# A change to a kernel

A Trainium2 kernel in raw Bass. Each change is traced through the code before it is run; then its result is given, and at the end why.

## The inputs

The reference program's inputs, by name, type and shape:

~~~text
x: float32 [64, 64, 1024]
cond_128: float32 [64, 128]
fside_S_0: float32 [64]
L0_cond_W0: float32 [128, 128]
L0_cond_b0: float32 [128]
L0_cond_W1: float32 [128, 128]
L0_cond_b1: float32 [128]
L0_cond_W2: float32 [128, 8]
L0_cond_b2: float32 [8]
L0_cond_weight: float32 [8, 64, 64, 1]
L0_cond_bias_k: float32 [8, 64]
L0_ffn_weight: float32 [1024, 1024]
L0_ffn_bias: float32 [1024]
L1_cond_weight: float32 [64, 16, 9]
L1_cond_c_weight: float32 [64, 128]
L1_ffn_W_q: int32 [1024, 1024]
L1_ffn_scale: float16 [1024, 8]
L1_ffn_zero: float16 [1024, 8]
L1_ffn_bias: float16 [1024]
~~~

## The kernel

This version passes the check below. Parts that the changes do not touch are left out, as marked.

~~~python
import concourse.bass as bass
from concourse import mybir
from contextlib import ExitStack
def adaln_ffn_kernel(nc, x, cond, fside, cw0, cb0, cw1, cb1, cw2, cb2, cwk, cbk,
                     f0w, f0b, convw, ctxw, f1q, f1s, f1z, f1b, out):
    fp32, bf16, fp16 = mybir.dt.float32, mybir.dt.bfloat16, mybir.dt.float16
    i32, i16 = mybir.dt.int32, mybir.dt.int16
    ALU, ACT, AX = mybir.AluOpType, mybir.ActivationFunctionType, mybir.AxisListType
    B, C, L = x.shape
    P = 128
    T = B * C // P
    NB = P // C
    K = cwk.shape[0]
    D = cond.shape[1]
    CG, TAPS = convw.shape[1], convw.shape[2]
    G = C // CG
    R8 = P // CG
    S = L // R8
    PAD = TAPS // 2
    KT = L // P
    NG = f1s.shape[1]
    H = 512
    Q4 = H // 2
    BG = NB * G
    SW = S + 2
# ... lines 26 to 31 left out
    with ctx:
        def sb(name, shape, dt):
            return ctx.enter_context(nc.sbuf_tensor(name, shape, dt))
        def sem(name):
            return ctx.enter_context(nc.semaphore(name))
        split_d = nc.dram_tensor("split_rows", (2, P, R8 * SW * 2), fp16, kind="Internal").ap()
        Y = sb("Y", [P, T * L], fp32)
# ... lines 39 to 47 left out
        def slot(n, k=1):
            return Y[:, n * L:(n + k) * L]
        def slot_dyn(t):
            return Y[:, bass.ds(t * L, L)]
        def mix_src(m, par, b):
            return pair[m][par * C:(par + 1) * C, :].rearrange("p (j t b) -> p b t j", t=T, b=NB)[:, b]
        def mix_dst(m, par, b):
            o = b * C + 32 * m + par
            return mixw[b * C:(b + 1) * C, :, o:o + 31:2]
        def held(eng, value):
            return value if isinstance(value, int) else eng.snap(value)
        def w0c(r):
            return fixed[:, (r % 2) * H:(r % 2 + 1) * H].bitcast(bf16)
        def w1i(n):
            return (slot(16 + n) if n < 5 else work[:, (n * L):(n + 1) * L]).bitcast(i32)
        def w1c(n):
            at = (8 * L, 7 * L, W0_SLOT, W0_SLOT, W0_SLOT + 1, 8 * L, 5 * L, 6 * L)[n]
            words = slot(at)[:, n % 2 * H:(n % 2 + 1) * H] if 2 <= n < 5 else work[:, at:at + H]
            return words.bitcast(fp16)
        mixw = work[:, 0:T * P].rearrange("p (t m) -> p t m", t=T)
        KP = 9 * K
        wkp9 = Y[0:KP, 20 * L:22 * L].bitcast(bf16)
        KC = C // K
        KF = C * C // KC
# ... lines 72 to 115 left out
        NS = 3 * TAPS
        NC = NS + 2
# ... lines 118 to 132 left out
        NGRP = len(groups)
# ... lines 134 to 146 left out
        pair = [ctx.enter_context(nc.psum_tensor(f"pair{n}", [P, 2 * H], fp32)) for n in range(4)]
        ps = [pair[n // 2][:, (n % 2) * H:(n % 2 + 1) * H] for n in range(8)]
        def turned_taps(q):
            return tapsf[:, q * H:(q + 1) * H].rearrange("p (r f a) -> p f r a", r=R8 // 2, a=CG)
        def taps_part(e, q):
            return taps16[:, e, :, :, 4 * q:4 * q + 4].rearrange("p h g r a -> p (h g) r a")
# ... lines 153 to 245 left out
        def turn_at(kind, n):
            return turn_order.index((kind, n))
        def split_row(g):
            return split[g * CG:(g + 1) * CG].rearrange("p r s e -> p (r s e)")
        def conv_row(g):
            return convin[:, g].rearrange("p s e -> p (s e)")
# ... lines 252 to 256 left out
            def load_mixing(t):
                sp.dma_start(slot(t), x_t[t]).then_inc(ld_x[t], 16)
            def load_w0(r):
                sp.dma_start(w0f[:, r, :], f0_rows[:, r, :]).then_inc(ld_w0[r], 16)
            def load_w1(n):
                sp.dma_start(w1i(n), f1q[n * P:(n + 1) * P, :]).then_inc(ld_f1[n], 16)
# ... lines 263 to 308 left out
            def load_x(t, n):
                sp.dma_start(slot_dyn(t), x_t[t]).then_inc(ld_x2[n], 16)
            def store(t):
                sp.wait_ge(res_done, 2 * t + 2)
                sp.wait_ge(x_step, 4)
                sp.dma_start(out_t[t], slot_dyn(t)).then_inc(stored, 16)
            def turn_q(t, n):
                sp.wait_ge(q_done, t - 2)
                sp.wait_ge(x_step, 4)
                load_x(t, n)
                sp.dma_start_transpose(out=qT[n], in_=qn[n]).then_inc(qT_in[n], 16)
            def turn(t, n, conv_read):
                both, back = held(sp, 2 * t + 2), held(sp, 16 * t - 16)
                if conv_read is not None:
                    conv_read = held(sp, conv_read)
                sp.wait_ge(lo_done, both)
                sp.dma_start(split_d[n], split.rearrange("p r s e -> p (r s e)")).then_inc(split_out, 16)
                sp.wait_ge(split_out, back)
                if conv_read is not None:
                    sp.wait_ge(conv_done, conv_read)
                sp.dma_start(convin.rearrange("p g s e -> p g (s e)"),
                             split_d[n].rearrange("(g c) (r f) -> (c r) g f", g=BG, r=R8)).then_inc(split_in, 16)
# ... lines 331 to 333 left out
            def move(t):
                sp.wait_ge(lo_done, 2 * t + 2)
                for b in range(NB):
                    if t:
                        sp.wait_ge(conv_done, b + 1)
                    for g in (b * G, b * G + 1):
                        sp.dma_start(conv_row(g), split_row(g)).then_inc(moved_sp[b], 16)
# ... lines 341 to 350 left out
            def phase2(t, n, more):
                store(t - 3)
                turn(t, n, 2 * t)
                if more:
                    turn_q(t + 2, n)
# ... lines 356 to 402 left out
            def times_w1(n):
                pool.wait_ge(zs_ev, 1)
                pool.wait_ge(w1_less, n + 1)
                nc.gpsimd.tensor_tensor(grp(w1c(n)), grp(w1c(n)), wide(scale_of(n)), ALU.mult).then_inc(w1d, 1)
            def round_w0(r):
                if r >= 2:
                    pool.wait_ge(wT_mm, turn_at("w0", r - 2) + 1)
                pool.wait_ge(w_chain, 3 * r + 3)
                nc.gpsimd.tensor_tensor(w0c(r), w0f[:, r, :], wz[r % 2], ALU.subtract).then_inc(w0q, 1)
# ... lines 412 to 488 left out
            def keep_mixed(t):
                for h in range(2 if t == T - 1 else 1):
                    c = slice(h * H, (h + 1) * H) if t == T - 1 else slice(0, L)
                    act.wait_ge(mixed, t + 1 + h)
                    nc.scalar.activation(slot(t)[:, c], pair[t % 2][:, c], ACT.Identity, bias=aggcol[:, t:t + 1])\
                        .then_inc(mixed_ev, 1)
            def keep_turned(dst, dt, at):
                act.wait_ge(wT_mm, at + 1)
                pb = ps[4 + at % 2][:, :].bitcast(dt).rearrange("p (k q) -> p k q", k=KT)
                nc.scalar.copy(dst, pb).then_inc(wT_ev, 1)
            def keep_w0(r):
                keep_turned(f0T[:, :, r * P:(r + 1) * P], bf16, turn_at("w0", r))
            def keep_w1(n):
                keep_turned(f1T[:, :, n * P:(n + 1) * P], fp16, turn_at("w1", n))
            def scale_w0(r):
                if r >= 2:
                    act.wait_ge(w0q, r - 1)
                nc.scalar.activation(wz[r % 2], w0f[:, r, :], ACT.Copy, scale=w_mul).then_inc(w0v, 1)
            def scaled(t, n=None):
                if n is None:
                    act.wait_ge(first_q, 6)
                else:
                    act.wait_ge(q_done, t - 3)
                nc.scalar.activation(expo[1 if n is None else n], slot_dyn(t), ACT.Copy, scale=x_wide).then_inc(wide_done, 1)
                nc.scalar.activation(slot_dyn(t), slot_dyn(t), ACT.Copy, scale=x_mul).then_inc(v_done, 1)
            def first_scaled(t):
                for h in range(2):
                    c = slice(h * H, (h + 1) * H)
                    act.wait_ge(x_step, 2)
                    if t == 0:
                        act.wait_ge(first_wide, h + 1)
                    nc.scalar.activation(slot(t)[:, c], slot(t)[:, c], ACT.Copy, scale=x_mul).then_inc(first_v, 1)
            def keep_first_q(t, h):
                pb = ps[(6 if t == 2 else 4) + h][:, 0:H // 2].bitcast(bf16).rearrange("p (k m) -> p k m", k=KT // 2)
                act.wait_ge(q_turned, 2 * t + h + 1)
                if t == 2:
                    act.wait_ge(f0_done, 2)
                nc.scalar.copy(qT[t % 2][:, 4 * h:4 * h + 4, :], pb).then_inc(qT_in[t % 2], 8)
# ... lines 527 to 539 left out
            def first_hi(h):
                act.wait_ge(x1_done, h + 1)
                s = slice(h * S // 2, (h + 1) * S // 2)
                v = slot(0).rearrange("p (s u r) -> p u r s", u=2, r=R8 // 2)
                nc.scalar.copy(skewed[:, :, :, s, 0], v[:, :, :, s]).then_inc(hi_done, 1)
            def yhi(t, n):
                for b in range(NB):
                    act.wait_ge(conv_done, 2 * t + b + 1)
                    nc.scalar.copy(y1s[n][:, 0, :, b * C:(b + 1) * C].rearrange("p r (g a) -> p g r a", g=G),
                                   ps[4 + b][:, :].rearrange("p (g r a) -> p g r a", g=G, r=R8)).then_inc(yhi_done, 1)
            def keep_sums(h):
                act.wait_ge(shifted_mm, h + 1)
                nc.scalar.copy(shifted[0:NS, h * H:(h + 1) * H], ps[h][0:NS, :]).then_inc(shifted_ev, 1)
            def keep_fixed(h):
                c = slice(h * H, (h + 1) * H)
                act.wait_ge(fixed_mm, h + 1)
                nc.scalar.copy(fixed[:, c], ps[2 + h][:, :]).then_inc(fixed_ev, 1)
                act.wait_ge(wsum_mm, h + 1)
                nc.scalar.copy(wsum[:, c], ps[6 + h][:, :]).then_inc(fixed_ev, 1)
# ... lines 559 to 608 left out
            def loop_step(t, n):
                scaled(t + 2, n)
                hi(t)
                yhi(t - 1, 1 - n)
# ... lines 613 to 622 left out
        def round_offset(dve, src, z, mul, step, n0):
            nc.vector.tensor_scalar(z.bitcast(i16), z.bitcast(i16), 0x7F80, 0x0040,
                                    ALU.bitwise_and, ALU.bitwise_or).then_inc(step, 1)
            dve.wait_ge(step, n0 + 1)
            nc.vector.tensor_scalar(z, z, 1.5 * 2.0 ** -6, FP8_STEP, ALU.max, ALU.mult).then_inc(step, 1)
            dve.wait_ge(step, n0 + 2)
            nc.vector.scalar_tensor_tensor(out=src, in0=src, scalar=mul, in1=z, op0=ALU.mult, op1=ALU.add)\
                .then_inc(step, 1)
        @block.vector
        def _(dve):
            def clear_mixw(n):
                nc.vector.memset(mixw[:, n * R8:(n + 1) * R8, :], 0.0).then_inc(mixw_zero, 1)
# ... lines 635 to 644 left out
            def largest_w0(r):
                dve.wait_ge(ld_w0[r], 16)
                nc.vector.tensor_reduce(w_rows[:, r:r + 1], w0f[:, r, :], AX.X, ALU.max,
                                        apply_absolute_value=True).then_inc(w_red, 1)
# ... lines 649 to 665 left out
            def scales(inv, mul, src, step):
                nc.vector.tensor_scalar(inv, src, 1e-12, 1.0 / FP8_MAX, ALU.max, ALU.mult).then_inc(step, 1)
                dve.wait_ge(step, 1)
                nc.vector.reciprocal(mul, inv).then_inc(step, 1)
                dve.wait_ge(step, 2)
            def place_last():
                dve.wait_ge(mixw_zero, 4)
                dve.wait_ge(mix_mm, 2)
                for b in range(NB):
                    ev = nc.vector.tensor_copy(mix_dst(1, 1, b), mix_src(1, 1, b))
                ev.then_inc(placed_dve, 1)
            def largest_mixed(n):
                t, k = groups[n]
                if t < T - 1:
                    dve.wait_ge(mixed_ev, t + k)
                    part = slot(t, k)
                else:
                    dve.wait_ge(mixed_ev, T + k)
                    part = slot(t)[:, k * H:(k + 1) * H]
                nc.vector.tensor_reduce(stat[:, n:n + 1], part, AX.X, ALU.max,
                                        apply_absolute_value=True).then_inc(mixed_red, 1)
            def less_w1(n):
                dve.wait_ge(zs_ev, 1)
                dve.wait_ge(ld_f1[n], 16)
                if 2 <= n < 5:
                    dve.wait_ge(w0q, n // 4 + 1)
                if n == 5:
                    dve.wait_ge(wT_mm, turn_at("w1", 0) + 1)
                if n >= 6:
                    dve.wait_ge(w1_less, n)
                grp = lambda a: a.rearrange("p (g k) -> p g k", g=NG)
                zero = zero_of(n).unsqueeze(2).to_broadcast([P, NG, L // NG])
                nc.vector.tensor_tensor(grp(w1c(n)), grp(w1i(n)), zero, ALU.subtract).then_inc(w1_less, 1)
# ... lines 699 to 763 left out
            def offset(t, n):
                dve.wait_ge(wide_done, t - 2)
                z = expo[n].bitcast(i16)
                nc.vector.tensor_scalar(z, z, 0x7F80, 0x0040, ALU.bitwise_and, ALU.bitwise_or).then_inc(q_step, 1)
                dve.wait_ge(q_step, 2 * t - 5)
                dve.wait_ge(v_done, t - 2)
                nc.vector.scalar_tensor_tensor(out=slot_dyn(t), in0=expo[n], scalar=FP8_LEAST, in1=slot_dyn(t),
                                               op0=ALU.max, op1=ALU.add).then_inc(q_step, 1)
            def quantise(t, n, ge):
                dve.wait_ge(qT_in[n], ge)
                dve.wait_ge(q_step, 2 * t - 4)
                nc.vector.scalar_tensor_tensor(out=qn[n], in0=expo[n], scalar=FP8_LEAST, in1=slot_dyn(t), op0=ALU.max,
                                               op1=ALU.subtract).then_inc(q_done, 1)
            def residual0(t, n, ge, hs=(0, 1)):
                dve.wait_ge(ld_x2[n], ge)
                for h in hs:
                    dve.wait_ge(f0_done, 2 * t + h + 1)
                    v = Y[:, bass.ds(t * L + h * H, H)]
                    nc.vector.scalar_tensor_tensor(out=v, in0=ps[h][:, :], scalar=acc_neg, in1=v, op0=ALU.mult,
                                                   op1=ALU.add).then_inc(x1_done, 1)
            def first_lo(h):
                dve.wait_ge(hi_done, h + 1)
                s = slice(h * S // 2, (h + 1) * S // 2)
                v = slot(0).rearrange("p (s u r) -> p u r s", u=2, r=R8 // 2)
                nc.vector.tensor_tensor(skewed[:, :, :, s, 1], v[:, :, :, s], skewed[:, :, :, s, 0], ALU.subtract)\
                    .then_inc(lo_done, 1)
            def lo(t):
                v = slot_dyn(t).rearrange("p (s r) -> p r s", r=R8)
                for h in range(2):
                    dve.wait_ge(hi_done, 2 * t + h + 1)
                    r = slice(4 * h, 4 * h + 4)
                    s = slice(h, h + S)
                    nc.vector.tensor_tensor(split[:, r, s, 1], v[:, r, :], split[:, r, s, 0], ALU.subtract)\
                        .then_inc(lo_done, 1)
            def ylo(t, n):
                for b in range(NB):
                    dve.wait_ge(yhi_done, 2 * t + b + 1)
                    part = lambda e: y1s[n][:, e, :, b * C:(b + 1) * C].rearrange("p r (g a) -> p g r a", g=G)
                    nc.vector.tensor_tensor(part(1), ps[4 + b][:, :].rearrange("p (g r a) -> p g r a", g=G, r=R8),
                                            part(0), ALU.subtract).then_inc(ylo_done, 1)
            def residual1(t, h):
                dve.wait_ge(f1_done, 2 * t + h + 1)
                v = Y[:, bass.ds(t * L + h * H, H)]
                nc.vector.tensor_tensor(v, ps[2 + h][:, :], v, ALU.add).then_inc(res_done, 1)
            def seed(t, h, first=False):
                if not first:
                    dve.wait_ge(res_done, 2 * t - 1 + h)
                c = slice(h * H, (h + 1) * H)
                nc.vector.scalar_tensor_tensor(out=ps[2 + h][:, :], in0=wsum[:, c], scalar=ctxcol[:, bass.ds(t, 1)],
                                               in1=fixed[:, c], op0=ALU.mult, op1=ALU.add).then_inc(seeded, 1)
# ... lines 814 to 841 left out
            def step(t, n, ge, more=True):
                residual1(t - 3, 1)
                if more:
                    offset(t + 1, 1 - n)
                    quantise(t + 1, 1 - n, ge if n else ge - 16)
                seed(t - 2, 1)
                residual0(t, n, ge)
                lo(t)
                residual1(t - 2, 0)
                ylo(t - 1, 1 - n)
                seed(t - 1, 0)
# ... lines 853 to 876 left out
        def _(pe):
            mm = nc.tensor.matmul
            def keep_clock(n):
                for _ in range(n):
                    mm(ps[7][:, 0:P], ident_b, ident_b, start=True, stop=True)
            pe.wait_ge(ident_made, 1)
            pe.wait_ge(ld["emb"], 16)
            nc.tensor.transpose(ps[0][:, 0:B], emb, ident[0:B, 0:B]).then_inc(mlp_mm, 1)
            pe.wait_ge(ld["mw0"], 32)
            pe.wait_ge(ones_made, 1)
            mm(ps[1][:, 0:B], mb0, ones[0:1, 0:B], start=True, stop=False)
            pe.wait_ge(mlp_ev, 1)
            mm(ps[1][:, 0:B], mw0, embT, start=False, stop=True).then_inc(mlp_mm, 1)
            pe.wait_ge(ld["mw1"], 32)
            mm(ps[2][:, 0:B], mb1, ones[0:1, 0:B], start=True, stop=False)
            pe.wait_ge(mlp_ev, 2)
            mm(ps[2][:, 0:B], mw1, h0T, start=False, stop=True).then_inc(mlp_mm, 1)
            pe.wait_ge(ld["mw2"], 32)
            mm(ps[3][0:B, 0:K], ones[0:1, 0:B], rowb, start=True, stop=False)
            pe.wait_ge(mlp_ev, 3)
            mm(ps[3][0:B, 0:K], h1T, mw2, start=False, stop=True).then_inc(mlp_mm, 1)
            pe.wait_ge(ident_cast, 2)
            keep_clock(16)
            pe.wait_ge(att_parts, 4)
            nc.tensor.transpose(ps[1][:, :].bitcast(bf16)[0:KP, 0:B], attp9,
                                ident_b[0:B, 0:B]).then_inc(attp_mm, 1)
            pe.wait_ge(mlp_ev, 7)
            nc.tensor.transpose(ps[6][0:K, 256:320], att, ident[0:B, 0:B]).then_inc(mlp_mm, 1)
            keep_clock(12)
            pe.wait_ge(ld["wkp"], 96)
            pe.wait_ge(ld["wkl"], 48)
            pe.wait_ge(attp_ev, 1)
            for q in range(4):
                for j in range(8):
                    o2 = 8 * q + j
                    last = mm(ps[q][:, j * B:(j + 1) * B], wkp9[:, o2 * 2 * C:(o2 + 1) * 2 * C],
                              attpT, start=True, stop=True)
                if q % 2:
                    last.then_inc(mix_mm, 1)
            pe.wait_ge(taps_made, 3)
            for w in range(R8):
                last = nc.tensor.transpose(pair[2][:, w * P:(w + 1) * P], taps_rows[:, w].rearrange("p c r -> p (c r)"),
                                           ident[:, :])
            last.then_inc(taps_mm, 1)
            pe.wait_ge(ld["mbk"], 32)
            pe.wait_ge(mlp_ev, 8)
            mm(ps[6][:, 320:384], mbk2, attT, start=True, stop=True).then_inc(mlp_mm, 1)
            def mixed_tile(t):
                pe.wait_ge(ld_x[t], 16)
                if t >= 2:
                    pe.wait_ge(mixed_ev, t - 1)
                for h in range(2):
                    last = mm(ps[2 * (t % 2) + h][:, :], mixw[:, t, :], slot(t)[:, h * H:(h + 1) * H],
                              start=True, stop=True)
                    if h or t == T - 1:
                        last.then_inc(mixed, 1)
                    if t == 1 and h == 0:
                        pe.wait_ge(w_red, R8 + 2)
                        mm(ps[7][:, 128:129], ones, w_all, start=True, stop=True).then_inc(w_pe, 1)
            def turned(at, dt, src, idt):
                if at >= 2:
                    pe.wait_ge(wT_ev, at - 1)
                else:
                    pe.wait_ge(taps_ev, 1)
                pb = ps[4 + at % 2][:, :].bitcast(dt)
                for k in range(KT):
                    last = nc.tensor.transpose(pb[:, k * P:(k + 1) * P], src(k), idt)
                last.then_inc(wT_mm, 1)
            def turned0(r):
                pe.wait_ge(w0q, r + 1)
                turned(turn_at("w0", r), bf16, lambda k: w0c(r)[:, k * P:(k + 1) * P], ident_b)
            def turned1(n):
                pe.wait_ge(w1d, n + 1)
                turned(turn_at("w1", n), fp16, lambda k: w1c(n)[:, bass.ds(R8 - 1 - k, S, R8)], ident_h)
            keep_clock(10)
            pe.wait_ge(placed_act, 3)
            pe.wait_ge(placed_dve, 1)
            for t in range(T):
                mixed_tile(t)
                if t == 0:
                    pe.wait_ge(w_red, R8 + 1)
                    nc.tensor.transpose(ps[7][0:1, 0:P], w_part, ident[:, :]).then_inc(w_pe, 1)
                if t == 1:
                    pe.wait_ge(ident_cast, 3)
                    pe.wait_ge(agg_done, 2)
                    pe.wait_ge(ld["zs"], 32)
                    for z in range(2):
                        for g in range(NG):
                            o8 = (z * NG + g) * KT
                            last = nc.tensor.transpose(ps[6][:, 384:384 + P // 2].bitcast(fp16)[:, o8:o8 + KT],
                                                       zst[:, z, g::NG], ident_h[0:KT, 0:KT])
                    last.then_inc(zs_mm, 1)
                if t == 11:
                    pe.wait_ge(ld["ctw"], 32)
                    nc.tensor.transpose(ps[6][:, P:2 * P], ctw, ident[:, :]).then_inc(mlp_mm, 1)
                if t == 13:
                    pe.wait_ge(mlp_ev, 9)
                    mm(ps[6][:, 0:B], ctwT, embT, start=True, stop=True).then_inc(mlp_mm, 1)
                if t == 17:
                    pe.wait_ge(w_step, 2)
                    pe.wait_ge(tapsum_red, 2)
                    for k in range(2):
                        last = nc.tensor.transpose(ps[7][0:NC, H - (2 - k) * P:H - (1 - k) * P],
                                                   tapcols[:, k * NC:(k + 1) * NC], ident[:, :])
                    last.then_inc(tapsum_mm, 1)
                if t in turns0:
                    turned0(turns0[t])
                if t in turns1:
                    turned1(turns1[t])
            def turned_first_q(t, h):
                pb = ps[(6 if t == 2 else 4) + h][:, 0:H // 2].bitcast(bf16)
                pe.wait_ge(first_q, 2 * t + h + 1)
                if t == 1:
                    pe.wait_ge(qT_in[0], 8 * h + 8)
                if t == 2:
                    pe.wait_ge(fixed_ev, 2 * h + 2)
                for k in range(4):
                    at = (4 * h + k) * P
                    last = nc.tensor.transpose(pb[:, k * P:(k + 1) * P], qn[t % 2][:, at:at + P], ident_b)
                last.then_inc(q_turned, 1)
            def keep_clock_wide(n):
                for _ in range(n):
                    mm(ps[5][:, :], ident_b, f0T[:, 0, 0:H], start=True, stop=True)
            def first_ffn0_by_columns():
                for h in range(2):
                    pe.wait_ge(shifted_ev, h + 1)
                    for k in range(KT):
                        if h == 0 and k % 4 == 0:
                            pe.wait_ge(qT_in[0], 2 * k + 8)
                        last = mm(ps[h][:, :], qT[0][:, k, :], f0T[:, k, h * H:(h + 1) * H],
                                  start=(k == 0), stop=(k == KT - 1))
                    last.then_inc(f0_done, 1)
            def first_ffn0(t, n, before):
                for kh in range(2):
                    pe.wait_ge(qT_in[n], before + 8 * kh + 8)
                    for h in range(2):
                        if kh == 0:
                            if t:
                                pe.wait_ge(x1_done, 2 * t - 1 + h)
                            else:
                                pe.wait_ge(shifted_ev, h + 1)
                        for k in range(4 * kh, 4 * kh + 4):
                            last = mm(ps[h][:, :], qT[n][:, k, :], f0T[:, k, h * H:(h + 1) * H],
                                      start=(k == 0), stop=(k == KT - 1))
                        if kh:
                            last.then_inc(f0_done, 1)
            def ffn0(t, n, ge):
                pe.wait_ge(qT_in[n], ge)
                for h in range(2):
                    pe.wait_ge(x1_done, 2 * t - 1 + h)
                    for k in range(KT):
                        last = mm(ps[h][:, :], qT[n][:, k, :], f0T[:, k, h * H:(h + 1) * H],
                                  start=(k == 0), stop=(k == KT - 1))
                    last.then_inc(f0_done, 1)
            def conv(t, first=False):
                if not (isinstance(t, int) and t < 2):
                    pe.wait_ge(split_in, 16 * t - 16)
                for b in range(NB):
                    if isinstance(t, int) and t < 2:
                        pe.wait_ge(moved_sp[b], 32 * t + 32)
                        pe.wait_ge(moved_pool[b], 32 * t + 32)
                    if not first:
                        pe.wait_ge(ylo_done, 2 * t - 1 + b)
                    for g in range(G):
                        parts = [(xp, wp, h) for xp, wp in ((0, 0), (0, 1), (1, 0)) for h in range(2)]
                        for j, (xp, wp, h) in enumerate(parts):
                            last = mm(ps[4 + b][:, g * P:(g + 1) * P], convin[:, b * G + g, h:h + S, xp],
                                      taps16[:, wp, h, g].rearrange("p r a -> p (r a)"),
                                      start=(j == 0), stop=(j == len(parts) - 1))
                    last.then_inc(conv_done, 1)
            def ffn1(t, n, h):
                pe.wait_ge(ylo_done, 2 * t + 2)
                pe.wait_ge(seeded, 2 * t + 1 + h)
                for e in range(2):
                    for k in range(KT):
                        last = mm(ps[2 + h][:, :], y1s[n][:, e, k, :], f1T[:, k, h * H:(h + 1) * H],
                                  start=False, stop=(e == 1 and k == KT - 1), skip_group_check=True)
                last.then_inc(f1_done, 1)
            def weight_sums(h, ks):
                c = slice(h * H, (h + 1) * H)
                for k in ks:
                    last = mm(ps[h][0:NS, :], windowc[:, 3 * (R8 - 1 - k):3 * (R8 - 1 - k) + NS], f1T[:, k, c],
                              start=(k == 0), stop=(k == KT - 1))
                if ks[-1] == KT - 1:
                    last.then_inc(shifted_mm, 1)
            def fixed_part(h):
                pe.wait_ge(shifted_ev, h + 1)
                mm(ps[2 + h][:, :], combT[:, 0:P], shifted[:, h * H:(h + 1) * H], start=True, stop=True)\
                    .then_inc(fixed_mm, 1)
            def wsum_part(h):
                mm(ps[6 + h][:, :], combT[:, P:2 * P], shifted[:, h * H:(h + 1) * H], start=True, stop=True)\
                    .then_inc(wsum_mm, 1)
            pe.wait_ge(wT_ev, 2 * KT)
            pe.wait_ge(window_parts, 2)
            pe.wait_ge(windowp_ones, 1)
            pe.wait_ge(mixed_ev, T - 1)
            weight_sums(0, range(0, 5))
            pe.wait_ge(mixed_red, NGRP + 1)
            nc.tensor.transpose(ps[7][0:1, 0:P], part_max, ident[:, :]).then_inc(x_pe, 1)
            weight_sums(0, range(5, KT))
            pe.wait_ge(mixed_red, NGRP + 2)
            mm(ps[7][:, 128:129], ones, x_all, start=True, stop=True).then_inc(x_pe, 1)
            weight_sums(1, range(KT))
            pe.wait_ge(tapsum_made, 1)
            pe.wait_ge(ld["b0"], 32)
            pe.wait_ge(mixed_ev, T + 1)
            fixed_part(0)
            turned_first_q(0, 0)
            wsum_part(0)
            turned_first_q(0, 1)
            first_ffn0_by_columns()
            turned_first_q(1, 0)
            turned_first_q(1, 1)
            fixed_part(1)
            first_ffn0(1, 1, 0)
            pe.wait_ge(x_step, 4)
            wsum_part(1)
            turned_first_q(2, 0)
            keep_clock_wide(4)
            turned_first_q(2, 1)
            keep_clock_wide(6)
            pe.wait_ge(taps_split, 4)
            conv(0, True)
            first_ffn0(2, 0, 16)
            def step(t, n, ge, first=False):
                if not first:
                    ffn0(t, n, ge)
                ffn1(t - 2, n, 0)
                conv(t - 1)
                ffn1(t - 2, n, 1)
            step(2, 0, 32, True)
            step(3, 1, 32)
            with pe.Fori(4, T - 1, 2) as i:
                step(i, 0, 8 * i + 16)
                step(i + 1, 1, 8 * i + 16)
            ffn1(T - 2, 0, 0)
            conv(T - 1)
            ffn1(T - 2, 0, 1)
            ffn1(T - 1, 1, 0)
            for n in range(2):
                pe.wait_ge(seeded, 2 * T + n)
                for e in range(2):
                    for k in range(KT):
                        last = mm(ps[3 * (1 - n)][:, 0:Q4], y1s[1][:, e, k, :],
                                  f1T[:, k, H + n * Q4:H + (n + 1) * Q4],
                                  start=False, stop=(e == 1 and k == KT - 1), skip_group_check=True)
                last.then_inc(f1_done, 1)
_INS = ['x', 'cond_128', 'fside_S_0', 'L0_cond_W0', 'L0_cond_b0', 'L0_cond_W1', 'L0_cond_b1', 'L0_cond_W2',
        'L0_cond_b2', 'L0_cond_weight', 'L0_cond_bias_k', 'L0_ffn_weight', 'L0_ffn_bias', 'L1_cond_weight',
        'L1_cond_c_weight', 'L1_ffn_W_q', 'L1_ffn_scale', 'L1_ffn_zero', 'L1_ffn_bias']
def kernel(**inputs):
    import numpy as _np
    import concourse.bacc as _bacc
    from concourse import mybir as _mybir
    from concourse.bass_utils import run_bass_kernel_spmd as _run
    nc = _bacc.Bacc("TRN2", target_bir_lowering=False, num_devices=1)
    arrays, args = {}, []
    for name in _INS:
        a = _np.ascontiguousarray(inputs[name])
        arrays[f"in_{name}_dram"] = a
        args.append(nc.dram_tensor(f"in_{name}_dram", a.shape, _mybir.dt.from_np(a.dtype), kind="ExternalInput").ap())
    out = nc.dram_tensor("out_dram", inputs['x'].shape, _mybir.dt.float32, kind="ExternalOutput").ap()
    adaln_ffn_kernel(nc, *args, out)
    return _run(nc, [arrays], core_ids=[0]).results[0]["out_dram"]
~~~

## The check

Each version is built for the chip and then run in the instruction-level simulator with its race detector on. The run must end, and the outputs must be finite and agree with the reference within bounds. A version can fail by a data race, a semaphore race, a deadlock, NaN or inf, wrong values, a read of memory that it has not written, or a refusal by the build. The simulator fills memory that was never written with NaN and refuses most reads of bytes that still belong to an earlier tile.

## Change 1, to the kernel above

~~~diff
--- before.py
+++ after.py
@@ -1081,6 +1081,7 @@
             pe.wait_ge(ld["b0"], 32)
             pe.wait_ge(mixed_ev, T + 1)
             fixed_part(0)
+            keep_clock_wide(2)
             turned_first_q(0, 0)
             wsum_part(0)
             turned_first_q(0, 1)
~~~

### Trace

1. The diff has one hunk, in the PE stream. After `fixed_part(0)` and before `turned_first_q(0, 0)` it adds `keep_clock_wide(2)`. That is two matmuls `mm(ps[5][:, :], ident_b, f0T[:, 0, 0:H], start=True, stop=True)`. They write PSUM bank 5 (`pair[2][:, 512:1024]`) and read `ident_b` and `f0T`. No semaphore is touched.

2. Legality. The stationary operand `ident_b` is 128 by 128 bf16. The moving operand `f0T[:, 0, 0:H]` is 128 by 512 bf16. The output is 512 fp32 columns, exactly 2048 bytes, one bank. The Trainium skill's PSUM page allows one matmul output of up to one bank, so this is legal.

3. Are the bytes of `f0T[:, 0, 0:512]` written before the read? `keep_w0(r)` writes `f0T[:, :, r * P:(r + 1) * P]`. Columns 0..127 come from r=0, 128..255 from r=1, 256..383 from r=2 and 384..511 from r=3. Each copy ends in `.then_inc(wT_ev, 1)`. With L=1024 (pairs of H=512 halves) KT is 8, so there are 8 w0 turns and 8 w1 turns, 16 in all. PE passes `pe.wait_ge(wT_ev, 2 * KT)`, value 16, before `weight_sums(0, range(0, 5))`, well before the new line. Every copy has completed by then, so no NaN enters and no write is still in flight.

4. `ident_b` is read after `pe.wait_ge(ident_cast, 2)`, and earlier `keep_clock(16)` and the `turned0` transposes read it behind that wait. The new read comes later on the same queue and is ordered after the same cast.

5. Who last touched bank 5 on another engine? `turned(at, ...)` writes `ps[4 + at % 2]`, so at = 1, 3, ..., 15 use bank 5. `keep_turned` on ACT reads it and increments `wT_ev`. The last reader is at=15, whose increment brings `wT_ev` to 16. The same wait of 16 closes this read against the new write. The earlier taps in `pair[2]` were drained behind `pe.wait_ge(taps_ev, 1)` before at=0 and at=1 wrote there.

6. Could another engine use bank 5 at the time of the new matmuls? In the printed code, nearby readers are `keep_sums` (banks 0, 1), `keep_fixed` (banks 2, 3, 6, 7), and the maxima and scale work in bank 7. `keep_first_q(0, 1)` reads bank 5, but only after `act.wait_ge(q_turned, 2)`. That value comes from `turned_first_q(0, 1)`, later in the PE stream. `keep_first_q(0, 0)` reads `ps[4]`, a different bank. `yhi` and `ylo` wait on `conv_done`, far later. Bodies of `first_quantise` and `first_widen` are left out; they do not decide this.

7. Is valid data in bank 5 destroyed? At the new place the first-q result for h=1 has not been produced. Order on PE: two wide matmuls into bank 5, `turned_first_q(0, 0)` into bank 4, `wsum_part(0)` into bank 6, then `turned_first_q(0, 1)` into bank 5. The skill's tensor engine page says matmuls start and complete in program order, and full-size tiles here involve no separate row tiles. The four transposes of h=1 therefore land last, over fp32 columns 0..255, and `keep_first_q` reads exactly `0:H // 2`. The leftover identity product in columns 256..511 is not read there. `conv(0, True)` later rewrites bank 5, each 128-column group opening with `start=(j == 0)`.

8. Accumulation bits. `start=True` clears bits in bank 5 only. Open groups at that point: `weight_sums(0)` and `weight_sums(1)` closed at k=7, and `fixed_part(0)` is a single closed matmul in bank 2. The `start=False` chains of `ffn1` depend on bits in banks 2 and 3 (and 0 at the tail), none of which is bank 5.

9. Waits and counts. `fixed_mm`, `q_turned`, `wsum_mm` and `shifted_mm` keep their counts, as the helper has no `then_inc`. It also has no wait, so it adds no edge for a cycle. The increment on `fixed_mm` sits on the `fixed_part` matmul itself, so `keep_fixed(0)` is merely joined by later PE work in another bank. The next transposes still wait on `first_q` 1 and 2.

10. Forecast: the riskiest access is the new write of bank 5 against ACT's `keep_turned` reads, closed by `pe.wait_ge(wT_ev, 2 * KT)`. The result is overwritten in PE order before anyone reads it. No fault was found, so a pass is expected.

Verdict before the run: it passes the check (chance of passing: 96 in 100).

### Result

The version passed the check.

## Why change 1 passed

A near version failed with a data race:

~~~text
PsumBankConflict: PSUM bank conflict (core 0): Activation READ(pair2) and the earlier PE WRITE(pair2) both use PSUM bank 5, partitions 0-31, and nothing orders them: the earlier instruction is PE instruction #333 and engine Activation is only synchronized with PE instructions through #332.
Prior Instruction I-1886 :  PE Matmult out=[dt.float32@pair2_set+512:[[1024, 128], [1, 512]]] in=[dt.bfloat16@f0T_set:[[8192, 128], [1, 512]], dt.bfloat16@small_set:[[1024, 128], [1, 128]]] start_tensor_calc=True stop_tensor_calc=True tile_size=(128, 128) tile_position=(0, 0) 
[cut]
~~~

From that version to this one:

~~~diff
--- before.py
+++ after.py
@@ -1086,5 +1086,4 @@
             wsum_part(0)
             turned_first_q(0, 1)
-            keep_clock_wide(1)
             first_ffn0_by_columns()
             turned_first_q(1, 0)
~~~

The weak spot is bank 5. `keep_clock_wide` writes `ps[5]`, and ACT reads `ps[5]` on both sides of the new line.

Before it, `keep_turned` reads the bank for odd `at`, the last being 15. `pe.wait_ge(wT_ev, 2 * KT)`, value 16, holds PE until that copy is complete.

After it, `keep_first_q(0, 1)` reads the bank behind `act.wait_ge(q_turned, 2 * t + h + 1)`, value 2. The increment to 2 sits on the last transpose of `turned_first_q(0, 1)`, issued on PE after the two wide matmuls. The tensor engine page of the Trainium skill says matmuls complete in program order, so `q_turned` at 2 covers them. The transposes also overwrite fp32 columns 0 to 255, the part that ACT reads.

The near version has one more `keep_clock_wide(1)` just after `turned_first_q(0, 1)`. Its write comes after the increment ACT waits for, and nothing on PE waits for ACT's copy first. The message shows this: the write to `pair2_set+512` is PE #333, and ACT is synchronized only through #332. The message does not name the reading instruction; it is likely `keep_first_q(0, 1)`. The deciding rule comes from the message and agrees with the PSUM page: different engines on one bank and quadrant need an order.

On a chip. No chip run of this version is shown, and a pass in the simulator leaves that open.

The trace in hindsight. The forecast was right. Steps 5, 6 and 7 decided it: the wait for `wT_ev` at 16 before the write, the wait for `q_turned` at 2 after it, and the PE order between. Step 6 is false where it says "`yhi` and `ylo` wait on `conv_done`": `ylo` waits on `yhi_done`, `2 * t + b + 1`, and reaches `conv_done` only through `yhi`. Step 6 also rested on left-out lines, since it set aside `first_quantise` and `first_widen` without their bodies; the pass shows no checker-visible conflict from them. The near message confirms step 2's operands: 512 fp32 columns out, bf16 `f0T`, and 128 columns of bf16 weights.

To carry over. When a filler matmul is added to a PE stream, find the other engines' accesses to its PSUM bank and quadrants on both sides: unless a barrier orders them, earlier ones must be waited for by PE, and later ones must wait, directly or through another engine (as `ylo` does through `yhi`), for an increment that shows the filler complete, such as one on the filler or on a PE matmul, transpose or drain placed after it.
